# A change to a kernel

A Trainium2 kernel in raw Bass. Each change is traced through the code before it is run; then its result is given, and at the end why.

## The inputs

The reference program's inputs, by name, type and shape:

~~~text
x: float32 [4, 256, 256]
ctx_512: float32 [4, 256, 64]
g_xattn: float32 [1]
g_ffn: float32 [1]
L0_xattn_W0: float32 [8, 64, 32]
L0_xattn_a_self0: float32 [8, 32]
L0_xattn_a_neigh0: float32 [8, 32]
L0_xattn_b0: float32 [8, 32]
L0_xattn_W1: float32 [8, 256, 32]
L0_xattn_a_self1: float32 [8, 32]
L0_xattn_a_neigh1: float32 [8, 32]
L0_xattn_b1: float32 [8, 32]
L0_ffn_w_router: float32 [8, 256]
L0_ffn_wg: float32 [8, 640, 256]
L0_ffn_wu: float32 [8, 640, 256]
L0_ffn_wd: float32 [8, 256, 640]
L0_ffn_sg: float32 [2, 640, 256]
L0_ffn_su: float32 [2, 640, 256]
L0_ffn_sd: float32 [2, 256, 640]
~~~

## The kernel

This version passes the check below. Parts that the changes do not touch are left out, as marked.

~~~python
import itertools
from contextlib import ExitStack
import concourse.bass as bass
from concourse import mybir
F32 = mybir.dt.float32
BF16 = mybir.dt.bfloat16
U32 = mybir.dt.uint32
I32 = mybir.dt.int32
ALU = mybir.AluOpType
ACT = mybir.ActivationFunctionType
AX = mybir.AxisListType
P = 128
B, N, D = 4, 256, 256
F_IN = 64
HEADS, FO = 8, 32
E, NSH, I = 8, 2, 640
T = B * N
HV = N // P
TT = T // P
KC = D // P
IC = I // P
TOPK = 2
SLOT_TILES = TOPK * TT + E - 1
REGION = T + P
REGIONS = E + 1
ROW = D + 8
W_COL, ID_COL = D, D + 1
QUAD = 4
UNITS = HV * HEADS // QUAD
LAYERS = 2
# ... lines 31 to 42 left out
T_ROWS = KINDS * HEADS
T_AT, S_AT, WA_COLS = 0, T_ROWS, T_ROWS + HEADS
A_COLS = SIDES * HEADS
RAMPS = 16
BATCHES = 2
BT = TT // BATCHES
PIECES = NSH * IC
# ... lines 50 to 54 left out
LOADS_IN = 16 * (QUADRANTS + 1)
RING = 3
WEIGHTS_AHEAD = 2
# ... lines 58 to 78 stand in the diff
    ready = UNITS * (L - 2) + 1
    if ORDER[L][1] == 1:
        ready = max(ready, UNITS * (layer_of(ORDER[L][0], 0) + 1) + 2)
# ... lines 82 to 89 stand in the diff
    if w < SECOND_FILL:
# ... lines 91 to 104 stand in the diff
        def bank(name, shape, dt=F32):
            return stack.enter_context(nc.psum_tensor(name, shape, dt))[(slice(None),) * len(shape)]
        def sem(name):
            return stack.enter_context(nc.semaphore(name))
        weights = sb("weights", [P, (E + NSH) * W_EXP])
        ring = [weights[:, SHARED_AT + i * W_GU:SHARED_AT + (i + 1) * W_GU] for i in range(RING)]
        late_rows = [[sb(f"rows{n}{k}", [P, HV, ROW]) for k in range(TOPK)] for n in range(PAIR, B)]
        x_norm_t = [sb(f"x_norm_t{c}", [P, KC, N]) for c in range(PAIR)]
        att_exp = sb("att_exp", [P, HV, D])
        ident = sb("ident", [P, P])
        router_w = sb("router_w", [P, KC, E])
        tanh_gates = sb("tanh_gates", [P, 2])
# ... lines 117 to 124 left out
        w1_sb = sb("w1_sb", [P, KC, D])
        wa_sb = sb("wa_sb", [P, 1 + KC, WA_COLS])
# ... lines 127 to 129 left out
        def carve(shape, until="attention"):
            n = 1
            for s in shape[1:]:
                n *= s
            a = scratch_at[until]
            scratch_at[until] = a + n
            assert scratch_at[until] <= scratch_end[until]
            v = weights[:, a:a + n]
            if len(shape) == 3:
                v = v.rearrange("p (a b) -> p a b", a=shape[1])
            return v
        x_in = [carve([P, HV, D], until="tail") if n < PAIR else sb(f"x_in{n}", [P, HV, D]) for n in range(B)]
# ... lines 142 to 146 left out
        ctx_sb = [carve([P, N]) for c in range(PAIR)]
        w0_sb = carve([P, D])
        first_sb = carve([P, KC * F_IN + LAYERS * KC * A_COLS])
        w0_t_sb = first_sb[:, 0:KC * F_IN].rearrange("p (k f) -> p k f", k=KC)
        w1_t_sb = carve([P, KC, D])
        a_sb = first_sb[:, KC * F_IN:].rearrange("p (c a) -> p c a", c=LAYERS * KC)
        gates_sb = carve([P, 2])
# ... lines 154 to 177 stand in the diff
        ps_f = bank("ps_f", [P, 512])
        ps_t = bank("ps_t", [P, 512])
# ... lines 180 to 185 stand in the diff
        ld_x = [sem(f"ld_x{n}") for n in range(B)]
        ld_ctx = [sem(f"ld_ctx{c}") for c in range(PAIR)]
        ld_shared = sem("ld_shared")
        ld_expert = [sem(f"ld_expert{e}") for e in range(E)]
        ring_filled = sem("ring_filled")
        const_step, ident_ready = sem("const_step"), sem("ident_ready")
        ramp_ready = sem("ramp_ready")
        wide_ready, wide_copied = sem("wide_ready"), sem("wide_copied")
        nodes_ready, t_copied, s_copied = sem("nodes_ready"), sem("t_copied"), sem("s_copied")
# ... lines 195 to 197 left out
        gates_ready, wa_summed, wa_ready = sem("gates_ready"), sem("wa_summed"), sem("wa_ready")
        dstep, bn_ready, var_ready, inv_ready, mask_ready = sem("dstep"), sem("bn_ready"), sem("var_ready"), sem("inv_ready"), sem("mask_ready")
        mask_step, moment_step, squares_ready, var_step = sem("mask_step"), sem("moment_step"), sem("squares_ready"), sem("var_step")
        pool_passed = sem("pool_passed")
        feat_ready, feat_copied = sem("feat_ready"), sem("feat_copied")
# ... lines 203 to 212 stand in the diff
        sent_ready, st_early_rows, st_late_rows = sem("sent_ready"), sem("st_early_rows"), sem("st_late_rows")
        gu_ready, tanh_ready, silu_ready, hid_ready = sem("gu_ready"), sem("tanh_ready"), sem("silu_ready"), sem("hid_ready")
        y_ready, y_saved = sem("y_ready"), sem("y_saved")
        st_base, st_late_base = sem("st_base"), sem("st_late_base")
        fill_step, st_fill, table_ready = sem("fill_step"), sem("st_fill"), sem("table_ready")
# ... lines 218 to 228 left out
        before = sb("before", [P, BT * E])
# ... lines 230 to 252 left out
        def _(sp):
            def load_ctx(n):
                sp.dma_start(ctx_sb[n % PAIR][0:F_IN, :], ctx_t[n]).then_inc(ld_ctx[n % PAIR], 16)
            def load_x(n):
                sp.dma_start(x_in[n], x[n * N:(n + 1) * N, :].rearrange("(h p) d -> p h d", p=P)).then_inc(ld_x[n], 16)
            load_ctx(0)
            load_x(0)
# ... lines 260 to 269 stand in the diff
            def spread_rows(L):
                c = L % PAIR
                sp.wait_ge(t_copied, L)
                sp.dma_start(t_rows[L], t_few[c][0:T_ROWS, :]).then_inc(st_t, 16)
# ... lines 274 to 276 left out
                for quad in range(QUADS):
                    half = KINDS * QUAD
                    src = t_rows[L, quad * half:(quad + 1) * half, :].rearrange("(o r) n -> o (r n)", o=1)
# ... lines 280 to 297 left out
            def load_tile(j, slot):
                row = sp.value_load(row_i[0:1, bass.ds(j, 1)], min_val=0, max_val=REGION * REGIONS - P)
                src = slots[bass.ds(row, P), :]
                for a in range(QUADRANTS):
                    sp.dma_start(tile_in[a * QUADRANT:(a + 1) * QUADRANT, slot, 0:D].rearrange("i (c e) -> i c e", c=QUADRANTS),
                                 src[:, a * D // QUADRANTS:(a + 1) * D // QUADRANTS].rearrange("(c i) e -> i c e", c=QUADRANTS)
                                 ).then_inc(r_ld[slot], 16)
                sp.dma_start(tile_in[:, slot, D:ROW], src[:, D:ROW]).then_inc(r_ld[slot], 16)
            def load_experts(first, last):
                for e in range(first, last):
# ... lines 308 to 314 stand in the diff
            sp.wait_ge(st_early_rows, 16 * TOPK * HV * PAIR)
            load_experts(FIRST_TAIL, E)
            sp.wait_ge(pads_ready, 1)
# ... lines 318 to 337 left out
        def _(pool):
            pool.memset(ident, 0.0).then_inc(const_step, 1)
            pool.memset(minus_half, -0.5).then_inc(const_step, 1)
# ... lines 341 to 346 stand in the diff
            pool.affine_select(out=below, in_=below, compare_op=ALU.is_gt, fill=0.0, base=0,
                               pattern=[[1, P]], channel_multiplier=-1).then_inc(ramp_ready, 1)
            for ramp, step, first, mult in ((ramp_pri, -1, E, 0), (ramp_128, P, 0, 0), (ramp_tile, 1, 0, 0),
# ... lines 350 to 360 left out
            def power(nth, c):
                if 0 < nth < B:
                    pool.wait_ge(squares_ready, nth)
                    pool.tensor_scalar(stats[c][:, :, 7:8], stats[c][:, :, 7:8], 1.0 / D, EPS, ALU.mult, ALU.add).then_inc(var_step, 1)
                    pool.wait_ge(var_step, nth)
                else:
                    pool.wait_ge(var_ready, 1 if nth == 0 else nth - B + 2)
                pool.tensor_tensor(stats[c][:, :, 7:8], stats[c][:, :, 7:8], minus_half.rearrange("p (a o) -> p a o", o=1),
                                   ALU.pow).then_inc(inv_ready, 1)
            def copy_rows(n):
                pool.wait_ge(x_norm_ready, HV * n + HV)
                pool.sem_inc(pool_passed, 1)
                pool.tensor_copy(rows[n][1][:, :, 0:D], rows[n][0][:, :, 0:D]).then_inc(rows_copied, 1)
            def send_rows(n):
                pool.wait_ge(sent_ready, n // PAIR + 1)
                pool.sem_inc(pool_passed, 1)
                for k in range(TOPK):
                    for half in range(HV):
                        pool.indirect_dma_start(
                            out=slots, out_offset=bass.IndirectOffsetOnAxis(ap=pos[:, n // PAIR, k, n % PAIR * HV + half:n % PAIR * HV + half + 1], axis=0),
                            in_=rows[n][k][:, half, :], in_offset=None).then_inc(st_early_rows if n < PAIR else st_late_rows, 16)
            def make_mask(n, c):
                pool.wait_ge(inv_ready, n + 1)
                for half in range(HV):
                    pool.tensor_scalar(mask[n][:, half, :], x_in[n][:, half, :], stats[c][:, half, 6:7], stats[c][:, half, 7:8],
# ... lines 386 to 395 stand in the diff
                send_rows(n)
            pool.wait_ge(st_fill, 16 * 2)
            pool.wait_ge(st_base, 16 * PAIR)
            pool.wait_ge(st_late_base, 16 * (B - PAIR))
# ... lines 400 to 411 left out
        @block.tensor
        def _(pe):
            def feature_sources(L):
# ... lines 415 to 421 stand in the diff
                if layer == 0:
                    pe.wait_ge(ld_ctx[n % PAIR], 16 * (n // PAIR + 1))
                else:
                    pe.wait_ge(wa_ready, 2)
                    pe.wait_ge(h0_ready, n + 1)
            def nodes(L):
                sources_ready(L)
                if L > 0:
# ... lines 430 to 435 stand in the diff
                        mm = pe.matmul(ps_n[:, N + half * HEADS:N + (half + 1) * HEADS], v[:, half * P:(half + 1) * P],
                                       wa[:, S_AT:S_AT + HEADS], start=(k == 0), stop=(k == len(src) - 1))
                if L > 0:
                    for k, (v, w, wa) in enumerate(src):
                        mm = pe.matmul(ps_n[0:T_ROWS, 0:N], wa[:, T_AT:T_AT + T_ROWS], v, start=(k == 0), stop=(k == len(src) - 1))
                mm.then_inc(nodes_ready, 1)
            def sum_columns(layer):
                rows_in = F_IN if layer == 0 else P
                for k in range(1 if layer == 0 else KC):
                    for c in range(KC):
                        lhs = w0_t_sb[:, c, :] if layer == 0 else w1_t_sb[:, c, k * P:(k + 1) * P]
                        mm = pe.matmul(ps_t[0:rows_in, k * A_COLS:(k + 1) * A_COLS], lhs, a_sb[:, layer * KC + c, :],
                                       start=(c == 0), stop=(c == KC - 1))
                mm.then_inc(wa_summed, 1)
            def first_wide(quad):
                v, w, wa = feature_sources(0)[0]
                for i in range(QUAD):
                    a = T_AT + quad * KINDS * QUAD + i
# ... lines 454 to 468 stand in the diff
            def turn(w):
                pe.wait_ge(probs_ready, w + 1)
                if w == 0:
                    pe.wait_ge(wide_copied, QUADS)
                else:
                    pe.wait_ge(probs_copied, w)
                for i in range(QUAD * HV):
                    mm = pe.transpose(ps_pt[:, i * P:(i + 1) * P], logits[:, w % AHEAD, i * P:(i + 1) * P], ident)
                mm.then_inc(probs_turned, 1)
            def weigh(w):
                L, u = w // UNITS, w % UNITS
# ... lines 480 to 525 stand in the diff
                    for k in range(KC):
                        mm = pe.matmul(dst[:, half * E:(half + 1) * E], x_norm_t[n % PAIR][:, k, half * P:(half + 1) * P],
                                       router_w[:, k, :], start=(k == 0), stop=(k == KC - 1))
                mm.then_inc(router_ready, 1)
# ... lines 530 to 547 left out
            def down(n, half, e, dst):
                for i in range(IC):
                    a = SHARED_DOWN_AT + e * W_DOWN + i * D
                    mm = pe.matmul(dst, hid_shared[:, e, i, half * P:(half + 1) * P], weights[:, a:a + D],
                                   start=(e == 0 and i == 0), stop=(e == NSH - 1 and i == IC - 1))
                if half == HV - 1 and e == NSH - 1:
                    mm.then_inc(y_ready, 1)
            def shared_piece(n, i):
                m = PIECES * (n - 1) + i
                if i == 0:
# ... lines 558 to 563 stand in the diff
            def filler(slot):
                n, piece = slot
                if n > 0:
                    shared_piece(n, piece)
# ... lines 568 to 584 left out
            sum_columns(0)
            sources_ready(0)
            pe.wait_ge(wa_ready, 1)
            first_wide(0)
# ... lines 589 to 624 stand in the diff
                    pe.wait_ge(probs_copied, ALL_UNITS)
                    if n > PAIR:
# ... lines 627 to 652 stand in the diff
            shared_down(2, 0, 1)
            for half in range(HV):
                shared_down(2, 1, half)
            for i in range(PIECES):
# ... lines 657 to 711 left out
        @block.scalar
        def _(act):
            act.dma_start(first_sb, first_cols).then_inc(ld_first, 16)
# ... lines 715 to 722 stand in the diff
                if n >= PAIR:
                    act.wait_ge(mask_ready, n - PAIR + 1)
                for half in range(HV):
                    act.activation(hidden[:, half * D:(half + 1) * D], x_in[n][:, half, :], ACT.Copy,
                                   accum_out=stats[c][:, half, 4:5]).then_inc(moment_step, 1)
# ... lines 728 to 739 left out
            def copy_nodes(L):
                act.wait_ge(nodes_ready, L + 1)
                if L >= PAIR:
                    act.wait_ge(max_ready, UNITS * (L - 1))
                act.activation(s_cols[L % PAIR].rearrange("p a h -> p (a h)"), ps_n[:, N:N + HV * HEADS], ACT.Copy).then_inc(s_copied, 1)
                if L > PAIR:
                    act.wait_ge(st_t, 16 * (L - PAIR))
# ... lines 747 to 776 stand in the diff
                    act.wait_ge(both_ready, 1)
                act.activation(router_exp[:, n % PAIR * HV:n % PAIR * HV + HV, :], src[:, 0:HV * E].rearrange("p (a e) -> p a e", a=HV),
                               ACT.Exp, scale=-1.0).then_inc(router_exped, 1)
            def tanh_piece(n, i, s):
                act.wait_ge(gu_ready, PIECES * n + i + 1)
# ... lines 782 to 787 left out
            copy_nodes(0)
            mask_stats(1)
# ... lines 790 to 813 stand in the diff
                if w in NODES_AT:
                    copy_nodes(NODES_AT[w])
                if w == 2:
                    mask_stats(2)
# ... lines 818 to 839 stand in the diff
                    if n == PAIR and i == 0:
                        router_exponent(3, ps_f)
# ... lines 842 to 875 left out
        def _(dve):
            count = [0]
            def link(ins):
                count[0] += 1
                ins.then_inc(dstep, 1)
                dve.wait_ge(dstep, count[0])
            def weigh_columns(layer):
                dve.wait_ge(wa_summed, layer + 1)
                if layer == 0:
                    wa, sums_a = wa_sb[0:F_IN, 0:1, :], ps_t[0:F_IN, 0:A_COLS].rearrange("p (k a) -> p k a", k=1)
                else:
                    wa, sums_a = wa_sb[:, 1:1 + KC, :], ps_t[:, 0:KC * A_COLS].rearrange("p (k a) -> p k a", k=KC)
                both = wa[:, :, T_AT:T_AT + T_ROWS].rearrange("p k (q d i) -> p k q d i", q=QUADS, d=KINDS)
                neigh = sums_a[:, :, 0:HEADS].rearrange("p k (q i) -> p k q i", q=QUADS)
                dve.tensor_copy(both[:, :, :, 0, :], neigh)
                dve.tensor_scalar(both[:, :, :, 1, :], neigh, LEAK, None, ALU.mult)
                dve.tensor_scalar(wa[:, :, S_AT:S_AT + HEADS], sums_a[:, :, HEADS:A_COLS], 1.0 - LEAK, None, ALU.mult
                                  ).then_inc(wa_ready, 1)
# ... lines 894 to 922 left out
            def mask_max(w):
                L, u = w // UNITS, w % UNITS
                n, layer = ORDER[L]
# ... lines 926 to 928 left out
                for i in range(QUAD):
                    v = logits[:, w % AHEAD, i * N:(i + 1) * N]
# ... lines 931 to 960 stand in the diff
            def normalise(n):
                c = n % PAIR
                dve.wait_ge(inv_ready, B + n + 1)
# ... lines 964 to 973 left out
            def shared_piece(n, i, s):
                silu_up(PIECES * n + i, tanh_ready, silu_ready, hid_ready, s, N, ps_chunk[s][:, 0:N],
                        ps_chunk[s][:, N:2 * N], hid_shared[:, i // IC, i % IC, :])
# ... lines 977 to 1022 left out
            def make_table():
# ... lines 1024 to 1044 left out
                dve.scalar_tensor_tensor(out=row_i, in0=expert_f, scalar=float(REGION), in1=start_r,
                                         op0=ALU.mult, op1=ALU.add).then_inc(table_ready, 1)
            def filled_piece(slot):
                if slot and slot[1] < PIECES:
# ... lines 1049 to 1088 stand in the diff
                if slots_now:
# ... lines 1090 to 1102 stand in the diff
                for i in range(PIECES):
                    tail_piece(n, i)
                    if n == PAIR and i == 1:
# ... lines 1106 to 1156 left out
def kernel(x, ctx_512, g_xattn, g_ffn, L0_xattn_W0, L0_xattn_a_self0, L0_xattn_a_neigh0, L0_xattn_b0,
# ... lines 1158 to 1187 left out
    arrays = {
# ... lines 1189 to 1191 left out
        "w1": np.asarray(L0_xattn_W1).transpose(1, 0, 2).reshape(D, HEADS * FO),
        "first_cols": np.concatenate([
            np.asarray(L0_xattn_W0).transpose(0, 2, 1).reshape(KC, P, F_IN).transpose(1, 0, 2).reshape(P, KC * F_IN),
            np.concatenate([by_head(L0_xattn_a_neigh0, L0_xattn_a_self0), by_head(L0_xattn_a_neigh1, L0_xattn_a_self1)], 0
# ... lines 1196 to 1202 stand in the diff
    }
    arrays = {n: np.ascontiguousarray(a) for n, a in arrays.items()}
    nc = bacc.Bacc("TRN2", target_bir_lowering=False, num_devices=1)
    args = {n: nc.dram_tensor(n, a.shape, mybir.dt.from_np(a.dtype), kind="ExternalInput").ap()
            for n, a in arrays.items()}
    args["t_rows"] = nc.dram_tensor("t_rows", (STREAM, T_ROWS, N), mybir.dt.float32, kind="Internal").ap()
    args["slots"] = nc.dram_tensor("slots", (REGIONS * REGION, ROW), mybir.dt.float32, kind="Internal").ap()
    args["out"] = nc.dram_tensor("out", (T + P, D), mybir.dt.float32, kind="ExternalOutput").ap()
# ... lines 1211 to 1213 left out
~~~

## The check

Each version is built for the chip and then run in the instruction-level simulator with its race detector on. The run must end, and the outputs must be finite and agree with the reference within bounds. A version can fail by a data race, a semaphore race, a deadlock, NaN or inf, wrong values, a read of memory that it has not written, or a refusal by the build. The simulator fills memory that was never written with NaN and refuses most reads of bytes that still belong to an earlier tile.

## Change 1, to the kernel above

~~~diff
--- before.py
+++ after.py
@@ -58,21 +58,30 @@
 PEELED = 4
 ROUTED_LOOPS = (SLOT_TILES - WEIGHTS_AHEAD - PEELED) // SLOTS_IN
 QUADS = HEADS // QUAD
+WIDE = FO + 1
 ORDER = ((0, 0), (1, 0), (2, 0), (0, 1), (3, 0), (1, 1), (2, 1), (3, 1))
 STREAM = len(ORDER)
 ALL_UNITS = STREAM * UNITS
 LAST = STREAM - 1
 PAIR = 2
 AHEAD = 4
+def first_layer(L):
+    return 0 <= L < STREAM and ORDER[L][1] == 0
 def second_layer(L):
     return 0 <= L < STREAM and ORDER[L][1] == 1
+def first_layers_to(L):
+    return sum(1 for at in range(L + 1) if first_layer(at))
+def second_layers_to(L):
+    return L + 1 - first_layers_to(L)
 def step_after(n, steps):
     return UNITS * (ORDER.index((n, 1)) + 1) + steps
-TURN_X_NORM = {step_after(n, UNITS - 1): n for n in range(PAIR)}
-COPY_X_NORM = {step_after(n, UNITS): n for n in range(PAIR)}
-CHOOSE = {step_after(PAIR - 1, UNITS + 1 + k): k for k in range(TOPK)}
+TURN_X_NORM = {step_after(n, 1): n for n in range(PAIR)}
+COPY_X_NORM = {step_after(n, 2): n for n in range(PAIR)}
+CHOOSE = {step_after(PAIR - 1, 3 + k): k for k in range(TOPK)}
 def routers_before(w):
     return sum(1 for at in COPY_X_NORM if at < w)
+def nodes_before(w):
+    return PAIR + sum(1 for at in NODES_AT if at <= w)
 def layer_of(n, layer):
     return ORDER.index((n, layer))
 def nodes_at(L):
@@ -82,8 +91,8 @@
     return ready
 NODES_AT = {nodes_at(L): L for L in range(PAIR, STREAM)}
 LAST_MASK_AT = nodes_at(layer_of(0, 1))
-FIRST_FILL = step_after(0, UNITS)
-SECOND_FILL = step_after(1, UNITS)
+FIRST_FILL = step_after(0, 2)
+SECOND_FILL = step_after(1, 2)
 def filler_slots(w):
     if w < FIRST_FILL:
         return ()
@@ -91,14 +100,14 @@
         first = 2 * (w - FIRST_FILL) - 1
         return tuple((0, FILL_ORDER[s]) if 0 <= s < len(FILL_ORDER) else None for s in (first, first + 1))
     first = 2 * (w - SECOND_FILL) - 1
-    return tuple((1, s) if s >= 0 else None for s in (first, first + 1))
-FILLED = 2 * (ALL_UNITS - SECOND_FILL) - 1
+    return tuple((1, s) if 0 <= s < PIECES else None for s in (first, first + 1))
+FILLED = min(PIECES, 2 * (ALL_UNITS - SECOND_FILL) - 1)
 def piece_bank(n, i):
     return (PIECES * (n - 1) + i) % 3 if n > 0 else i % 2
 def gate_col(i):
     c0, cw = GATE_CHUNKS[i * P // 256]
     return 2 * c0 + i * P - c0, 2 * c0 + cw + i * P - c0
-def build(nc, x, ctx_t, w0, w1, first_cols, w1_t, gates, bias_t, w_router, w_routed, w_shared, t_rows, slots, out):
+def build(nc, x, ctx_t, w0, w1, first_cols, w1_t, gates, bias_rows, w_router, w_routed, w_shared, t_rows, slots, out):
     with ExitStack() as stack:
         def sb(name, shape, dt=F32):
             return stack.enter_context(nc.sbuf_tensor(name, shape, dt))[(slice(None),) * len(shape)]
@@ -154,24 +163,17 @@
         t_wide = [carve([P, QUADS * KINDS, QUAD * N]) for c in range(PAIR)]
         t_few = [carve([P, N]) for c in range(PAIR)]
         s_cols = [carve([P, HV, HEADS]) for c in range(PAIR)]
-        feat = [carve([P, HV, D]) for c in range(PAIR)]
+        feat = [carve([P, HV, HEADS * WIDE]).rearrange("p m (h f) -> p m h f", f=WIDE) for c in range(PAIR)]
         logits = carve([P, AHEAD, QUAD * N])
         probs_t = carve([P, 2, QUAD * HV * P])
         neg_max = carve([P, AHEAD, QUAD])
-        sums = carve([P, PAIR, HV * HEADS], until="tail")
-        o_inv = carve([P, HV * HEADS], until="tail")
-        invb = carve([P, QUADS, N], until="tail")
-        bias = carve([P, 3, LAYERS * QUADS], until="tail")
+        o_inv = carve([P, HV, HEADS], until="tail")
+        bias_wide = carve([P, HEADS, FO], until="tail")
         stats = [carve([P, HV, 8], until="tail") for c in range(PAIR)]
-        att = carve([P, QUADS, N], until="tail")
-        inv_wide = att.rearrange("p a (h f) -> p (a h) f", f=FO)
-        elu = [carve([P, QUADS, N], until="tail") for c in range(PAIR)]
+        att = carve([P, HV, D], until="tail")
         h0_t = [carve([P, KC, N], until="tail") for n in range(PAIR)] + [
             v.rearrange("p (k n) -> p k n", k=KC) for v in (spare_in[:, 2 * HV * D:3 * HV * D], spare_t)]
         rows = [[carve([P, HV, ROW], until="tail") for k in range(TOPK)] for n in range(PAIR)] + late_rows
-        def bias_col(kind, layer, quad):
-            a = layer * QUADS + quad
-            return bias[:, kind, a:a + 1]
         ps_c = bank("ps_c", [P, 2, 512])
         ps_pt = bank("ps_pt", [P, QUAD * HV * P])
         ps_y = ps_pt.rearrange("p (h c d) -> p h c d", h=HV, c=PAIR)
@@ -180,6 +182,8 @@
         ps_o = bank("ps_o", [P, 512])
         ps_n = bank("ps_n", [P, 512])
         ps_chunk = (ps_c[:, 0, :], ps_c[:, 1, :], ps_n)
+        ps_half = [b[:, 0:HEADS * WIDE].rearrange("p (h f) -> p h f", f=WIDE) for b in (ps_o, ps_t)]
+        ps_router = ps_n[:, N + HV * HEADS:]
         ps_wide = (ps_c.rearrange("p a n -> p (a n)"), ps_pt)
         ld_w0, ld_w1, ld_router = sem("ld_w0"), sem("ld_w1"), sem("ld_router")
         ld_first, ld_w1_t, ld_gates = sem("ld_first"), sem("ld_w1_t"), sem("ld_gates")
@@ -203,10 +207,11 @@
         bent_ready, max_ready = sem("bent_ready"), sem("max_ready")
         probs_ready, probs_turned = sem("probs_ready"), sem("probs_turned")
         probs_copied = sem("probs_copied")
-        o_ready, o_read, exp_ready = sem("o_ready"), sem("o_read"), sem("exp_ready")
-        sums_inverted, invb_turned, invb_copied = sem("sums_inverted"), sem("invb_turned"), sem("invb_copied")
-        h0_ready, h1_ready, h1_turned, h1_read = sem("h0_ready"), sem("h1_ready"), sem("h1_turned"), sem("h1_read")
-        ld_bias, bias_ready = sem("ld_bias"), sem("bias_ready")
+        o_ready = [sem(f"o_ready{half}") for half in range(HV)]
+        o_read = [sem(f"o_read{half}") for half in range(HV)]
+        att_turned, att_exped, exp_ready = sem("att_turned"), sem("att_exped"), sem("exp_ready")
+        h0_ready, h1_ready, h1_read = sem("h0_ready"), sem("h1_ready"), sem("h1_read")
+        ld_bias, ones_ready, feat_biased = sem("ld_bias"), sem("ones_ready"), sem("feat_biased")
         x_norm_ready, x_norm_turned, x_norm_copied = sem("x_norm_ready"), sem("x_norm_turned"), sem("x_norm_copied")
         rows_copied, router_ready, router_exped = sem("rows_copied"), sem("router_ready"), sem("router_exped")
         both_ready, ranks_ready, ranks_read = sem("both_ready"), sem("ranks_ready"), sem("ranks_read")
@@ -260,10 +265,11 @@
             load_ctx(1)
             load_x(1)
             sp.dma_start(w0_sb[0:F_IN, :], w0).then_inc(ld_w0, 16)
+            sp.dma_start(w0_sb[F_IN:F_IN + 1, :], bias_rows[0:1, :]).then_inc(ld_w0, 16)
             sp.dma_start(gates_sb, gates.rearrange("(o d) -> o d", o=1).to_broadcast([P, 2])).then_inc(ld_gates, 16)
             sp.dma_start(w1_t_sb, w1_t.rearrange("(k p) n -> p k n", p=P)).then_inc(ld_w1_t, 16)
             sp.dma_start(w1_sb, w1.rearrange("(k p) n -> p k n", p=P)).then_inc(ld_w1, 16)
-            sp.dma_start(bias[:, 0, :], bias_t).then_inc(ld_bias, 16)
+            sp.dma_start(bias_wide.rearrange("p h f -> p (h f)"), bias_rows[1:2, :].to_broadcast([P, D])).then_inc(ld_bias, 16)
             sp.dma_start(router_w, w_router.rearrange("(k p) e -> p k e", p=P)).then_inc(ld_router, 16)
             for n in range(PAIR, B):
                 load_x(n)
@@ -308,7 +314,8 @@
                     sp.dma_start(weights[:, e * W_EXP:(e + 1) * W_EXP], w_routed[e]).then_inc(ld_expert[e], 16)
             sp.wait_ge(max_ready, ALL_UNITS)
             sp.wait_ge(probs_turned, ALL_UNITS)
-            sp.wait_ge(o_ready, STREAM)
+            sp.wait_ge(o_ready[0], STREAM)
+            sp.wait_ge(o_ready[1], STREAM)
             load_experts(FIRST_SCRATCH, FIRST_TAIL)
             sp.wait_ge(x_norm_ready, HV * B)
             sp.wait_ge(y_saved, PAIR)
@@ -341,6 +348,8 @@
             pool.wait_ge(const_step, 2)
             pool.affine_select(out=ident, in_=ident, compare_op=ALU.not_equal, fill=1.0, base=0,
                                pattern=[[-1, P]], channel_multiplier=1).then_inc(ident_ready, 1)
+            for c in range(PAIR):
+                pool.memset(feat[c].rearrange("p m h f -> p (m h f)"), 1.0).then_inc(ones_ready, 1)
             pool.memset(ones_bf, 1.0).then_inc(ramp_ready, 1)
             pool.memset(below, 1.0).then_inc(const_step, 1)
             pool.wait_ge(const_step, 3)
@@ -386,10 +395,24 @@
                                        ALU.subtract, ALU.mult).then_inc(mask_step, 1)
                 pool.wait_ge(mask_step, HV * (n + 1))
                 pool.tensor_scalar(mask[n], mask[n], 1.0, MASK, ALU.subtract, ALU.mult).then_inc(mask_ready, 1)
+            def add_bias(L):
+                pool.wait_ge(feat_copied, L + 1)
+                for m in range(HV):
+                    v = feat[L % PAIR][:, m, :, 0:FO]
+                    pool.tensor_tensor(v, v, bias_wide, ALU.add).then_inc(feat_biased, 1)
             for n in range(B):
                 power(n, n % PAIR)
                 make_mask(n, n % PAIR)
-            for n in range(B):
+            pool.wait_ge(ld_bias, 16)
+            add_bias(layer_of(0, 1))
+            power(B, 0)
+            copy_rows(0)
+            add_bias(layer_of(1, 1))
+            add_bias(layer_of(2, 1))
+            power(B + 1, 1)
+            copy_rows(1)
+            add_bias(layer_of(3, 1))
+            for n in range(PAIR, B):
                 power(B + n, n % PAIR)
                 copy_rows(n)
             for n in range(B):
@@ -415,7 +438,7 @@
                 n, layer = ORDER[L]
                 if layer == 0:
                     v = ctx_sb[n % PAIR]
-                    return [(v[0:F_IN, :], w0_sb[0:F_IN, :], wa_sb[0:F_IN, 0, :])]
+                    return [(v[0:F_IN, :], None, wa_sb[0:F_IN, 0, :])]
                 return [(h0_t[n][:, k, :], w1_sb[:, k, :], wa_sb[:, 1 + k, :]) for k in range(KC)]
             def sources_ready(L):
                 n, layer = ORDER[L]
@@ -430,6 +453,8 @@
                     pe.wait_ge(s_copied, L)
                 if L > 1:
                     pe.wait_ge(t_copied, L - 1)
+                if L == LAST:
+                    pe.wait_ge(router_exped, routers_before(nodes_at(L)))
                 src = feature_sources(L)
                 for half in range(HV):
                     for k, (v, w, wa) in enumerate(src):
@@ -454,15 +479,24 @@
                     mm = pe.matmul(ps_wide[quad][:, i * N:(i + 1) * N], wa[:, a:a + 1].to_broadcast([F_IN, P]), v, start=True, stop=True)
                 mm.then_inc(wide_ready, 1)
             def features(L):
-                if ORDER[L][1] == 1:
-                    pe.wait_ge(ld_w1, 16)
                 if L > 0:
                     pe.wait_ge(feat_copied, L)
                 if L >= PAIR:
-                    pe.wait_ge(invb_copied, L - 1)
-                src = feature_sources(L)
+                    ended = L - PAIR
+                    if first_layer(ended):
+                        pe.wait_ge(h0_ready, first_layers_to(ended))
+                    elif second_layers_to(ended) <= PAIR:
+                        pe.wait_ge(x_norm_copied, second_layers_to(ended))
+                n, layer = ORDER[L]
+                if layer == 0:
+                    pe.wait_ge(ld_ctx[n % PAIR], 16 * (n // PAIR + 1))
+                    src = [(ctx_sb[n % PAIR][0:F_IN + 1, :], w0_sb[0:F_IN + 1, :])]
+                else:
+                    pe.wait_ge(ld_w1, 16)
+                    pe.wait_ge(h0_ready, n + 1)
+                    src = [(h0_t[n][:, k, :], w1_sb[:, k, :]) for k in range(KC)]
                 for half in range(HV):
-                    for k, (v, w, wa) in enumerate(src):
+                    for k, (v, w) in enumerate(src):
                         mm = pe.matmul(ps_f[:, half * D:(half + 1) * D], v[:, half * P:(half + 1) * P], w,
                                        start=(k == 0), stop=(k == len(src) - 1))
                 mm.then_inc(feat_ready, 1)
@@ -480,46 +514,33 @@
                 half, quad = u // 2, u % 2
                 if u == 0:
                     pe.wait_ge(feat_copied, L + 1)
-                    if L > 0:
-                        pe.wait_ge(o_read, L)
+                    if second_layer(L):
+                        pe.wait_ge(feat_biased, HV * second_layers_to(L))
+                if quad == 0 and L > 0:
+                    pe.wait_ge(o_read[half], L)
+                if w == UNITS // 2:
+                    pe.wait_ge(wa_ready, 2)
                 pe.wait_ge(probs_copied, w + 1)
-                for m in range(HV):
-                    for i in range(QUAD):
-                        h = quad * QUAD + i
-                        mm = pe.matmul(ps_o[i * FO:(i + 1) * FO, quad * N + half * P:quad * N + (half + 1) * P],
-                                       feat[L % PAIR][:, m, h * FO:(h + 1) * FO],
-                                       probs_t[:, w % 2, (i * HV + m) * P:(i * HV + m + 1) * P],
-                                       start=(m == 0), stop=(m == HV - 1))
-                if u == UNITS - 1:
-                    mm.then_inc(o_ready, 1)
-            def turn_rows(src, done):
+                for i in range(QUAD):
+                    for m in range(HV):
+                        mm = pe.matmul(ps_half[half][:, quad * QUAD + i, :], probs_t[:, w % 2, (i * HV + m) * P:(i * HV + m + 1) * P],
+                                       feat[L % PAIR][:, m, quad * QUAD + i, :], start=(m == 0), stop=(m == HV - 1))
+                if quad == QUADS - 1:
+                    mm.then_inc(o_ready[half], 1)
+            def turn_rows(src, dst, done):
                 for half in range(HV):
                     for k in range(KC):
-                        mm = pe.transpose(ps_t[:, (k * HV + half) * P:(k * HV + half + 1) * P],
+                        mm = pe.transpose(dst[:, (k * HV + half) * P:(k * HV + half + 1) * P],
                                           src[:, half, k * P:(k + 1) * P], ident)
                 mm.then_inc(done, 1)
-            def spread_inverse(L):
-                pe.wait_ge(sums_inverted, L + 1)
+            def turn_att(L):
+                for half in range(HV):
+                    pe.wait_ge(o_read[half], L + 1)
                 pe.wait_ge(feat_copied, min(L + 2, STREAM))
-                if L > 0:
-                    pe.wait_ge(invb_copied, L)
-                for quad in range(QUADS):
-                    for half in range(HV):
-                        a = half * HEADS + quad * QUAD
-                        v = inv_wide[:, a:a + QUAD, :].rearrange("p h f -> p (h f)")
-                        mm = pe.transpose(ps_f[:, quad * N + half * P:quad * N + (half + 1) * P], v, ident)
-                mm.then_inc(invb_turned, 1)
-            def turn_h1(L):
-                n = ORDER[L][0]
-                pe.wait_ge(h1_ready, n + 1)
-                for half in range(HV):
-                    for quad in range(QUADS):
-                        mm = pe.transpose(ps_t[:, half * D + quad * P:half * D + (quad + 1) * P],
-                                          elu[L % PAIR][:, quad, half * P:(half + 1) * P], ident)
-                mm.then_inc(h1_turned, 1)
-            def turn_x_norm(n):
+                turn_rows(att, ps_f, att_turned)
+            def turn_x_norm(n, dst):
                 pe.wait_ge(x_norm_ready, HV * (n + 1))
-                turn_rows(rows[n][0], x_norm_turned)
+                turn_rows(rows[n][0], dst, x_norm_turned)
             def router(n, dst):
                 pe.wait_ge(x_norm_copied, n + 1)
                 for half in range(HV):
@@ -558,6 +579,7 @@
                     pe.wait_ge(x_norm_copied, n + 1)
                 if m == 2:
                     pe.wait_ge(y_saved, 1)
+                    pe.wait_ge(router_exped, PAIR)
                 if m >= 3:
                     pe.wait_ge(hid_ready, PIECES * n + i - 2)
                 gate_up(n, i, ps_chunk[piece_bank(n, i)])
@@ -589,36 +611,39 @@
             nodes(0)
             first_wide(1)
             nodes(1)
-            pe.wait_ge(ld_w0, 16)
+            pe.wait_ge(ld_w0, 16 * 2)
+            pe.wait_ge(ones_ready, 2 * PAIR)
             features(0)
-            pe.wait_ge(ld_w1_t, 16)
-            sum_columns(1)
-            features(1)
             for w in range(ALL_UNITS):
                 L, u = w // UNITS, w % UNITS
                 slots_now = filler_slots(w)
                 turn(w)
+                if w == 0:
+                    features(1)
                 if slots_now and slots_now[0]:
                     filler(slots_now[0])
                 if w in NODES_AT:
                     nodes(NODES_AT[w])
                 if w > 0:
                     weigh(w - 1)
-                if u == 1 and 2 <= L + 1 < STREAM:
+                if w == 1:
+                    pe.wait_ge(ld_w1_t, 16)
+                    sum_columns(1)
+                if w in COPY_X_NORM:
+                    pe.wait_ge(s_copied, nodes_before(w))
+                    pe.wait_ge(t_copied, nodes_before(w) - 1)
+                    if w >= SECOND_FILL:
+                        pe.wait_ge(y_saved, 1)
+                    router(COPY_X_NORM[w], ps_router)
+                if u == 2 and 2 <= L + 1 < STREAM:
                     features(L + 1)
-                if w in COPY_X_NORM:
-                    router(COPY_X_NORM[w], ps_t)
                 if slots_now and slots_now[1]:
                     filler(slots_now[1])
-                if u == 3:
-                    spread_inverse(L)
-                if u == 1 and second_layer(L - 1):
-                    if routers_before(w) > 0:
-                        pe.wait_ge(router_exped, routers_before(w))
-                    turn_h1(L - 1)
+                if u == 0 and first_layer(L - 1):
+                    turn_att(L - 1)
                 if w in TURN_X_NORM:
-                    pe.wait_ge(h1_read, TURN_X_NORM[w] + 1)
-                    turn_x_norm(TURN_X_NORM[w])
+                    pe.wait_ge(feat_copied, L + 1)
+                    turn_x_norm(TURN_X_NORM[w], ps_f)
             def shared_down(n, e, half):
                 pe.wait_ge(hid_ready, PIECES * n + IC * (e + 1))
                 if e == 0 and half == 0:
@@ -627,26 +652,26 @@
                         pe.wait_ge(y_saved, n - 1)
                 down(n, half, e, ps_y[:, half, n % PAIR, :])
             weigh(ALL_UNITS - 1)
-            turn_x_norm(2)
-            shared_piece(1, FILLED)
-            pe.wait_ge(invb_copied, STREAM)
+            turn_x_norm(2, ps_f)
+            for i in range(FILLED, PIECES):
+                shared_piece(1, i)
+            shared_down(1, 0, 0)
+            pe.wait_ge(x_norm_copied, 3)
             ranks(0, ps_f)
-            shared_piece(1, FILLED + 1)
-            pe.wait_ge(x_norm_copied, 3)
-            turn_h1(LAST)
-            shared_piece(1, FILLED + 2)
+            shared_down(1, 0, 1)
+            shared_down(1, 1, 0)
             pe.wait_ge(ranks_read, 1)
             router(2, ps_f)
-            for e, half in itertools.product(range(NSH), range(HV)):
-                shared_down(1, e, half)
-            turn_x_norm(3)
+            shared_down(1, 1, 1)
+            pe.wait_ge(o_read[1], STREAM)
+            turn_x_norm(3, ps_t)
             for i in range(PIECES):
                 shared_piece(2, i)
                 if i == 0:
                     pe.wait_ge(router_exped, 3)
                     router(3, ps_f)
                 if i == 4:
-                    pe.wait_ge(o_read, STREAM)
+                    pe.wait_ge(o_read[0], STREAM)
                     ranks(1, ps_o)
                 if i == 7:
                     shared_down(2, 0, 0)
@@ -715,8 +740,8 @@
             def copy_features(L):
                 act.wait_ge(feat_ready, L + 1)
                 if L >= PAIR:
-                    act.wait_ge(o_ready, L - PAIR + 1)
-                act.activation(feat[L % PAIR].rearrange("p a d -> p (a d)"), ps_f, ACT.Copy).then_inc(feat_copied, 1)
+                    act.wait_ge(o_ready[1], L - PAIR + 1)
+                act.activation(feat[L % PAIR][:, :, :, 0:FO], ps_f.rearrange("p (m h f) -> p m h f", m=HV, f=FO), ACT.Copy).then_inc(feat_copied, 1)
             def mask_stats(n):
                 c = n % PAIR
                 act.wait_ge(ld_x[n], 16)
@@ -747,30 +772,29 @@
                 if L > 0:
                     act.activation(t_few[L % PAIR][0:T_ROWS, :], ps_n[0:T_ROWS, 0:N], ACT.Copy).then_inc(t_copied, 1)
             def exponent(w):
-                L, u = w // UNITS, w % UNITS
                 act.wait_ge(max_ready, w + 1)
                 for i in range(QUAD):
                     v = logits[:, w % AHEAD, i * N:(i + 1) * N]
-                    s = u * QUAD + i
-                    ins = act.activation(v, v, ACT.Exp, bias=neg_max[:, w % AHEAD, i:i + 1], scale=-1.0,
-                                         accum_out=sums[:, L % PAIR, s:s + 1])
+                    ins = act.activation(v, v, ACT.Exp, bias=neg_max[:, w % AHEAD, i:i + 1], scale=-1.0)
                 ins.then_inc(probs_ready, 1)
             def copy_turned(w):
                 act.wait_ge(probs_turned, w + 1)
                 act.activation(probs_t[:, w % 2, :], ps_pt, ACT.Copy).then_inc(probs_copied, 1)
-            def copy_inverse(L):
-                act.wait_ge(invb_turned, L + 1)
-                if L > 0:
-                    act.wait_ge(o_read, L)
-                act.activation(invb.rearrange("p a n -> p (a n)"), ps_f, ACT.Copy).then_inc(invb_copied, 1)
             def elu_exponent(L):
-                act.wait_ge(o_read, L + 1)
-                for quad in range(QUADS):
-                    ins = act.activation(att_exp[:, quad, :], att[:, quad, :], ACT.Exp, bias=bias_col(0, ORDER[L][1], quad))
-                ins.then_inc(exp_ready, 1)
-            def copy_x_norm(n):
+                if first_layer(L):
+                    act.wait_ge(att_turned, first_layers_to(L))
+                    src = ps_f
+                else:
+                    for half in range(HV):
+                        act.wait_ge(o_read[half], L + 1)
+                    src = att.rearrange("p h d -> p (h d)")
+                flat = att_exp.rearrange("p h d -> p (h d)")
+                act.activation(flat, src, ACT.Exp).then_inc(att_exped, 1)
+                act.wait_ge(att_exped, L + 1)
+                act.activation(flat, flat, ACT.Relu, bias=1.0, scale=-1.0).then_inc(exp_ready, 1)
+            def copy_x_norm(n, src=ps_f):
                 act.wait_ge(x_norm_turned, n + 1)
-                act.activation(x_norm_t[n % PAIR].rearrange("p k n -> p (k n)"), ps_t, ACT.Copy).then_inc(x_norm_copied, 1)
+                act.activation(x_norm_t[n % PAIR].rearrange("p k n -> p (k n)"), src, ACT.Copy).then_inc(x_norm_copied, 1)
             def router_exponent(n, src):
                 act.wait_ge(router_ready, n + 1)
                 if n >= PAIR:
@@ -790,24 +814,23 @@
             copy_first_wide(1)
             copy_nodes(1)
             exponent(0)
+            act.wait_ge(ones_ready, 2 * PAIR)
             copy_features(0)
             for w in range(ALL_UNITS):
                 L, u = w // UNITS, w % UNITS
                 slots_now = filler_slots(w)
-                if u == 0 and L > 0:
-                    copy_inverse(L - 1)
-                if w in COPY_X_NORM:
-                    copy_x_norm(COPY_X_NORM[w])
-                if u == 2 and 2 <= L + 1 < STREAM:
+                if u == 3 and 2 <= L + 1 < STREAM:
                     copy_features(L + 1)
                 if w + 1 < ALL_UNITS:
                     exponent(w + 1)
-                if w == 0:
+                if w == 1:
                     copy_features(1)
+                if w in COPY_X_NORM:
+                    copy_x_norm(COPY_X_NORM[w])
                 if slots_now and slots_now[0] and slots_now[0][1] < PIECES:
                     tanh_piece(*slots_now[0], piece_bank(*slots_now[0]))
                 copy_turned(w)
-                if u == 0 and L > 0:
+                if u == 0 and second_layer(L - 1) or u == 1 and first_layer(L - 1):
                     elu_exponent(L - 1)
                 if w == LAST_MASK_AT:
                     mask_stats(B - 1)
@@ -818,22 +841,19 @@
                     act.wait_ge(ld_gates, 16)
                     act.activation(tanh_gates, gates_sb, ACT.Tanh).then_inc(gates_ready, 1)
                 if w in COPY_X_NORM:
-                    router_exponent(COPY_X_NORM[w], ps_t)
+                    router_exponent(COPY_X_NORM[w], ps_router)
                 if slots_now and slots_now[1] and slots_now[1][1] < PIECES:
                     tanh_piece(*slots_now[1], piece_bank(*slots_now[1]))
                 if w == SECOND_FILL:
                     store_base(0)
             def shared_tanh(n, i):
                 tanh_piece(n, i, piece_bank(n, i))
-            copy_inverse(LAST)
             copy_x_norm(2)
-            shared_tanh(1, FILLED)
+            for i in range(FILLED, PIECES):
+                shared_tanh(1, i)
             elu_exponent(LAST)
-            for i in range(FILLED + 1, PIECES):
-                shared_tanh(1, i)
-                if i == FILLED + 2:
-                    router_exponent(2, ps_f)
-            copy_x_norm(3)
+            router_exponent(2, ps_f)
+            copy_x_norm(3, ps_t)
             for n in range(PAIR, B):
                 for i in range(PIECES):
                     shared_tanh(n, i)
@@ -931,30 +951,27 @@
                     ins = dve.tensor_tensor_reduce(v, v, mask[n][:, u // 2, :], -1.0, BIG, ALU.add, ALU.min,
                                                    neg_max[:, w % AHEAD, i:i + 1])
                 ins.then_inc(max_ready, 1)
-            def invert_sums(L):
-                dve.wait_ge(probs_ready, UNITS * (L + 1))
-                link(dve.reciprocal(o_inv, sums[:, L % PAIR, :]))
-                dve.tensor_copy(inv_wide, o_inv.rearrange("p (h o) -> p h o", o=1).to_broadcast([P, HV * HEADS, FO])
-                                ).then_inc(sums_inverted, 1)
-            def divide(L):
-                c = L % PAIR
-                dve.wait_ge(o_ready, L + 1)
-                dve.wait_ge(invb_copied, L + 1)
-                dve.tensor_tensor(att, ps_o.rearrange("p (a n) -> p a n", a=QUADS), invb, ALU.mult).then_inc(o_read, 1)
-                dve.wait_ge(o_read, L + 1)
-                for quad in range(QUADS):
-                    ins = dve.tensor_scalar(elu[c][:, quad, :], att[:, quad, :], bias_col(1, ORDER[L][1], quad),
-                                            bias_col(2, ORDER[L][1], quad), ALU.max, ALU.add)
-                link(ins)
+            def divide(L, half):
+                dve.wait_ge(o_ready[half], L + 1)
+                if half == 0 and L > 0:
+                    dve.wait_ge(att_turned, first_layers_to(L - 1))
+                link(dve.reciprocal(o_inv[:, half, :].rearrange("p (h o) -> p h o", o=1), ps_half[half][:, :, FO:WIDE]))
+                dve.tensor_tensor(att[:, half, :].rearrange("p (h f) -> p h f", f=FO), ps_half[half][:, :, 0:FO],
+                                  o_inv[:, half, :].rearrange("p (h o) -> p h o", o=1).to_broadcast([P, HEADS, FO]), ALU.mult
+                                  ).then_inc(o_read[half], 1)
             def end_elu(L):
                 n, layer = ORDER[L]
-                c = L % PAIR
                 dve.wait_ge(exp_ready, L + 1)
-                dst, done = (h0_t[n], h0_ready) if layer == 0 else (elu[c], h1_ready)
-                dve.scalar_tensor_tensor(out=dst, in0=att_exp, scalar=1.0, in1=elu[c], op0=ALU.min, op1=ALU.add).then_inc(done, 1)
+                if layer == 0:
+                    less = att_exp.rearrange("p h d -> p (h d)").rearrange("p (k n) -> p k n", k=KC)
+                    dve.scalar_tensor_tensor(out=h0_t[n], in0=less, scalar=-1.0, in1=ps_f.rearrange("p (k n) -> p k n", k=KC),
+                                             op0=ALU.mult, op1=ALU.max).then_inc(h0_ready, 1)
+                else:
+                    dve.scalar_tensor_tensor(out=att_exp, in0=att_exp, scalar=-1.0, in1=att, op0=ALU.mult, op1=ALU.max
+                                             ).then_inc(h1_ready, 1)
             def add_attention(n):
-                dve.wait_ge(h1_turned, n + 1)
-                dve.scalar_tensor_tensor(out=x_in[n], in0=ps_t.rearrange("p (h d) -> p h d", h=HV), scalar=tanh_gates[:, 0:1],
+                dve.wait_ge(h1_ready, n + 1)
+                dve.scalar_tensor_tensor(out=x_in[n], in0=att_exp, scalar=tanh_gates[:, 0:1],
                                          in1=x_in[n], op0=ALU.mult, op1=ALU.add).then_inc(h1_read, 1)
                 dve.wait_ge(h1_read, n + 1)
                 row_stats(x_in[n], n % PAIR, n + 2)
@@ -1049,40 +1066,40 @@
                     shared_piece(*slot, piece_bank(*slot))
             def tail_piece(n, i):
                 shared_piece(n, i, piece_bank(n, i))
+            for c in range(PAIR):
+                dve.memset(ctx_sb[c][F_IN:F_IN + 1, :], 1.0).then_inc(ones_ready, 1)
             weigh_columns(0)
             first_mask_stats()
             bend(0)
             mask_max(0)
             bend(1)
             mask_max(1)
-            weigh_columns(1)
             bend(2)
             mask_max(2)
             for w in range(ALL_UNITS):
                 L, u = w // UNITS, w % UNITS
                 slots_now = filler_slots(w)
                 if u == 3:
-                    invert_sums(L)
+                    divide(L, 0)
                 if u == 0 and L > 0:
-                    divide(L - 1)
+                    divide(L - 1, 1)
                 if w + 3 < ALL_UNITS:
                     bend(w + 3)
                 if slots_now:
                     filled_piece(slots_now[0])
-                if u == 2 and second_layer(L - 1):
+                if u == 1 and second_layer(L - 1):
                     normalise(ORDER[L - 1][0])
                 if w + 3 < ALL_UNITS:
                     mask_max(w + 3)
-                if w == 0:
-                    dve.wait_ge(ld_bias, 16)
-                    dve.tensor_scalar(bias[:, 1, :], bias[:, 0, :], -1.0, None, ALU.mult)
-                    link(dve.tensor_scalar(bias[:, 2, :], bias[:, 0, :], -1.0, None, ALU.add))
+                if w == 1:
+                    weigh_columns(1)
                 if w == UNITS:
                     dve.wait_ge(gates_ready, 1)
                     dve.wait_ge(ramp_ready, RAMPS)
-                if u == 0 and L > 0:
+                if u == 1 and first_layer(L - 1):
                     end_elu(L - 1)
-                if u == 1 and second_layer(L - 1):
+                if u == 0 and second_layer(L - 1):
+                    end_elu(L - 1)
                     add_attention(ORDER[L - 1][0])
                 if w in CHOOSE:
                     choose(0, CHOOSE[w])
@@ -1090,13 +1107,12 @@
                     filled_piece(slots_now[1])
                 if w == SECOND_FILL - 1:
                     save_base(0, ps_n.rearrange("p (h d) -> p h d", h=HV))
-            divide(LAST)
-            tail_piece(1, FILLED)
+            divide(LAST, 1)
+            for i in range(FILLED, PIECES):
+                tail_piece(1, i)
             end_elu(LAST)
+            add_attention(3)
             place(0, ps_f)
-            tail_piece(1, FILLED + 1)
-            add_attention(3)
-            tail_piece(1, FILLED + 2)
             normalise(3)
             save_base(1, ps_y[:, :, 1, :])
             for n in range(PAIR, B):
@@ -1196,7 +1212,7 @@
                            ).reshape(LAYERS * KC, P, A_COLS).transpose(1, 0, 2).reshape(P, LAYERS * KC * A_COLS)], 1),
         "w1_t": np.asarray(L0_xattn_W1).transpose(0, 2, 1).reshape(HEADS * FO, D),
         "gates": np.concatenate([np.asarray(g_xattn).reshape(-1), np.asarray(g_ffn).reshape(-1)]),
-        "bias_t": np.stack([np.asarray(L0_xattn_b0), np.asarray(L0_xattn_b1)]).reshape(LAYERS * QUADS, P).transpose(1, 0),
+        "bias_rows": np.stack([np.asarray(L0_xattn_b0).reshape(D), np.asarray(L0_xattn_b1).reshape(D)]),
         "w_router": np.asarray(L0_ffn_w_router).transpose(1, 0),
         "w_routed": np.concatenate(all_rows(by_quadrant(L0_ffn_wg), by_quadrant(L0_ffn_wu), L0_ffn_wd), -1),
         "w_shared": np.concatenate([a for part in all_rows(L0_ffn_sg, L0_ffn_su, L0_ffn_sd) for a in part], -1),
~~~

### Trace

1. Hunks in order.
- Constants: TURN/COPY/CHOOSE and both fills move two or three steps earlier; FILLED is capped at PIECES; `bias_t` becomes `bias_rows`.
- Carves: `feat` gets 33 columns per head; `sums`, `invb`, `elu` and `bias` go; `bias_wide` comes; `att` becomes row-major.
- Banks: `ps_half` = `ps_o`, `ps_t`; `ps_router` = `ps_n` from column 272.
- Semaphores: `o_ready` and `o_read` become pairs; `att_turned`, `att_exped`, `ones_ready`, `feat_biased` are new.
- SP: bias row into `w0_sb`, broadcast into `bias_wide`, expert load waits on both halves.
- Pool: memset of `feat`, `add_bias`, reordered power/copy_rows.
- PE: features, weigh, turn_att, router bank, tail order.
- ACT: copy_features, ELU in two ops, no row sums.
- DVE: divide per half, new end_elu, moved normalise and choose, tail.

2. Numbers. UNITS = 2*8/4 = 4, ALL_UNITS = 32. (0,1) is L=3 and (1,1) is L=5, so TURN = {17:0, 25:1}, COPY = {18:0, 26:1}, CHOOSE = {27:0, 28:1}, FIRST_FILL = 18, SECOND_FILL = 26. NODES_AT = 1, 6, 9, 13, 17, 22 for L = 2..7. FILLED = min(10, 11) = 10: at w=31 the slots are s=9 and None, and the tail loops over `range(FILLED, PIECES)` are empty. All ten pieces are covered.

3. Is the math kept? `probs_t` chunk `i*HV+m` has keys on partitions and queries on columns, so `ps_half[half][:, head, :]` is [128 queries, 33], with column 32 the sum from the ones column. Rows of softmax sum to one, so a bias on the features equals a bias on the output. ELU: relu(1-e^x) times -1, max x, gives e^x-1 below 0 and x above. `add_attention` now reads row-major `att_exp`, matching `x_in`.

4. Are the new bytes written before they are read? Row 64 of `ctx_sb` comes from DVE memsets, row 64 of `w0_sb` from the second `ld_w0` DMA. PE waits `ld_w0, 16*2` and `ones_ready, 2*PAIR`. Pool gives 2 and DVE 2, so 4 is the final total and no subset meets it. Reloads of ctx write rows 0:F_IN only. ACT also waits `ones_ready` 4 before overwriting `feat[...,0:FO]`. Partition starts 0 and 64 are legal.

5. `feat` lifetime. ACT waits `o_ready[1] >= L-1` before slot L%2 is reused; half 1 is the last reader and matmuls complete in order. `add_bias` waits `feat_copied, L+1`; weigh at u=0 waits `feat_biased` = 2, 4, 6, 8 for L = 3, 5, 6, 7. Pool order: add_bias(3) needs ACT w=11; power(B,0) needs DVE w=16; copy_rows(0) w=17; add_bias(5) ACT w=19, used by PE at w=21; add_bias(6) w=23; power/copy_rows(1) DVE w=24 and 25; add_bias(7) ACT w=27, used at PE w=29. No cycle.

6. Is `ps_t` free for half 1? sum_columns(1) writes it at w=1, DVE reads it at w=1, and the first half-1 write is weigh(2), guarded by `if w == UNITS // 2: pe.wait_ge(wa_ready, 2)`. Later blocks wait `o_read[half], L`. Each matmul pair (m=0, m=1) finishes before the next `start`, so a cleared bank-wide bit harms no open group.

7. `ps_f`. Block L=0: features(1) at w=0 waits feat_copied 1; turn_att(0) at w=4 waits o_read 1 and feat_copied 2; ACT exp at w=5, DVE end_elu at w=5; features(2) at w=6 waits h0_ready 1. Middle: turn_x_norm(0) at w=17 waits feat_copied 5; features(5) at w=18 waits x_norm_copied 1. features(6) at w=22 needs h0_ready 4, from DVE w=21. features(7) at w=26 needs x_norm_copied 2, from ACT w=26 before anything that needs features(7). This closes.

8. `att` and `att_exp`. divide(L,0) waits att_turned of the earlier first layers; a second-layer predecessor ended through exp_ready on the same DVE queue. ACT rewrites `att_exp` only after o_read L+1, which lies behind end_elu(L-1) in DVE order. Its in-place Relu waits `att_exped, L+1`. The reciprocal is linked before its use, which the Trainium skill's SBUF/VectorE warning about same-engine read-after-write on the Vector engine asks for. Only one PSUM input tensor stands in each new DVE op.

9. Could w=16 lock? DVE divide(3,1) needs weigh(15), probs_copied 16, from ACT w=15. ACT elu_exponent(3) then follows copy_turned(16), whose turn needs only probs_ready 17 and probs_copied 16. DVE end_elu(3) waits for it; ACT w=16 needs max_ready 18, done at DVE w=15. Free.

10. `ps_n` shared by nodes, router and pieces. router(0) at w=18 waits s_copied 7 and t_copied 6, reached by copy_nodes(6) at ACT w=17. nodes(7) at w=22 waits router_exped 1. router(1) at w=26 waits s_copied 8, t_copied 7 and y_saved 1 (DVE w=25). Piece m=2 at w=27 waits router_exped 2. The PSUM page's rule to guard by bank is met here.

11. Do the image-0 downs meet nodes(7) in `ps_n`? FILL_ORDER and the filler's down branch are left out. With ten pieces first, the downs are s=10..13, at w=23 to 25, after nodes(7). A down at s=7 or earlier would now fall before nodes(7), where the old schedule put s=5 at w=23. Printed lines do not decide it; it stays a risk.

12. Tail. turn_x_norm(2) in `ps_f`, copied, ranks(0), place(0), router(2): place follows add_attention(3), which needs exp_ready 8, which ACT gives before router_exponent(2). shared_down(1,1,1) comes last and gives y_ready 2. `ps_t` waits o_read[1] 8; `ps_o` waits o_read[0] 8. router(3) waits x_norm_copied 4, which ACT gives before its pieces. shared_down(2,0,0) waits hid_ready 25, behind save_base(1) on DVE, so no bank collision.

13. Space. Attention carve grows by 32 words for `feat`; the tail part loses invb, elu and sums against 256 for `bias_wide`. The limits `scratch_end` are left out, and growth is 128 bytes.

14. Weighing. No fault follows from the printed lines. The riskiest new access is the router in `ps_n`, closed by the s_copied/t_copied waits and `pe.wait_ge(router_exped, routers_before(nodes_at(L)))`. What remains open is the hidden filler order of step 11. The version is expected to pass.

Verdict before the run: it passes the check (chance of passing: 66 in 100).

### Result

The version passed the check.

## Why change 1 passed

A near version failed with a data race:

~~~text
RaceCondition: Serialization hazard (Pool instruction with Q7 core 4 writing SBUF partitions 64-79 then Pool instruction with Q7 core 0 writing SBUF partitions 64-79): the earlier instruction is Pool instruction #8 and engine Pool is only synchronized with Pool instructions through #6 when the current instruction issues; two Q7 cores both reading, or both writing, the same 16 SBUF partitions at the same time can corrupt data and hang the Pool engine (seen on trn2 hardware). Make the Pool engine wait for the earlier instruction's completion before it issues the current one.
Earlier instruction:
[cut]
~~~

From that version to this one:

~~~diff
--- before.py
+++ after.py
@@ -349,6 +349,4 @@
             pool.affine_select(out=ident, in_=ident, compare_op=ALU.not_equal, fill=1.0, base=0,
                                pattern=[[-1, P]], channel_multiplier=1).then_inc(ident_ready, 1)
-            for c in range(PAIR):
-                pool.memset(ctx_sb[c][F_IN:F_IN + 1, :], 1.0).then_inc(ones_ready, 1)
             for c in range(PAIR):
                 pool.memset(feat[c].rearrange("p m h f -> p (m h f)"), 1.0).then_inc(ones_ready, 1)
@@ -1069,4 +1067,6 @@
             def tail_piece(n, i):
                 shared_piece(n, i, piece_bank(n, i))
+            for c in range(PAIR):
+                dve.memset(ctx_sb[c][F_IN:F_IN + 1, :], 1.0).then_inc(ones_ready, 1)
             weigh_columns(0)
             first_mask_stats()
~~~

The fragile spot is the ones row for the bias. It is one partition, `ctx_sb[c][F_IN:F_IN + 1, :]`, starting at 64. The near version wrote it with `pool.memset`, placed directly after the `affine_select` on `ident` and before the full-height `feat` memsets.

The deciding rule comes from the message: two Q7 cores must not both write the same 16 partitions unless the earlier Pool instruction has completed. Cores count from the operand's start partition. In a Pool instruction starting at 0, partitions 64-79 belong to core 4; in one starting at 64 they belong to core 0. The pair is likely the `affine_select` as instruction #8, then the first `ctx_sb` memset, since Pool was synchronized only through #6 and no wait stands between them. The buffers differ, but the shared partitions suffice.

In this version the row is written by `dve.memset(ctx_sb[c][F_IN:F_IN + 1, :], 1.0).then_inc(ones_ready, 1)`. The neighbouring Pool instructions that are printed start at partition 0, so each core keeps its own partitions. PE still waits `ones_ready, 2 * PAIR`, which only all four increments reach: two from Pool, two from DVE. The message reports this hazard as seen on trn2 hardware. The passing version on a chip: not run.

The trace in hindsight. The forecast was right. Step 4 carried the new row: it named the DVE memsets and the total of 4. No step tested Q7 core ownership, the near version's fault.

Step 1 is false in "two or three steps earlier": TURN, COPY, CHOOSE and both fills each move by two. Step 9 is false in "max_ready 18, done at DVE w=15": `mask_max(w + 3)` issues index 17 at w=14. Its conclusion of no lock stands.

Step 11 (order of the filler's downs) and step 13 (`scratch_end`) rested on left-out lines; the pass settles both for the build and simulator.

To carry over. When a change adds a Pool instruction on a slice that starts at a partition other than 0, check whether a neighbouring Pool instruction with another start gives the same 16 partitions to a different Q7 core with no completion wait between, even if the buffers differ.
